# A change to a kernel

A Trainium2 kernel in raw Bass. Each change is traced through the code before it is run; then its result is given, and at the end why.

## The inputs

From the reference program:

~~~python
kernel_name = 'mk_decoder_postln_d4_seqx_r8_cb5e9e'
~~~

The reference program's inputs, by name, type and shape:

~~~text
x: float32 [32, 128, 128]
ctx_768: float32 [32, 77, 96]
mask_BxS_bf1: bool [32, 128]
mask_BxS2_bf1: bool [32, 77]
L0_attn_W_Q: float32 [32, 128, 32]
L0_attn_W_K: float32 [32, 128, 32]
L0_attn_W_V: float32 [256, 128, 1]
L0_attn_W_O: float32 [256, 1, 128]
L0_attn_b_Q: float32 [32, 32]
L0_attn_b_K: float32 [32, 32]
L0_attn_b_V: float32 [256, 1]
L0_attn_virtual_k: float32 [16, 32, 32]
L0_attn_virtual_v: float32 [16, 256, 1]
L0_xattn_Wq: float32 [128, 512]
L0_xattn_Wk: float32 [96, 512]
L0_xattn_Wv: float32 [96, 512]
L0_xattn_Wo: float32 [512, 128]
L0_xattn_bo: float32 [128]
L0_ffn_norm_scale: float32 [128]
L0_ffn_gate_w: float32 [128, 8]
L0_ffn_gate_b: float32 [8]
L0_ffn_mlp1_w: float32 [8, 128, 512]
L0_ffn_mlp1_b: float32 [8, 512]
L0_ffn_mlp2_w: float32 [8, 256, 128]
L0_ffn_mlp2_b: float32 [8, 128]
L1_attn_Wq: float32 [128, 128]
L1_attn_bq: float32 [128]
L1_attn_Wk: float32 [128, 128]
L1_attn_bk: float32 [128]
L1_attn_Wv: float32 [128, 128]
L1_attn_bv: float32 [128]
L1_attn_Wo: float32 [128, 128]
L1_attn_bo: float32 [128]
L1_xattn_w_q: float32 [128, 128]
L1_xattn_b_q: float32 [128]
L1_xattn_w_k: float32 [96, 128]
L1_xattn_b_k: float32 [128]
L1_xattn_w_v: float32 [96, 128]
L1_xattn_b_v: float32 [128]
L1_xattn_w_o: float32 [128, 128]
L1_xattn_b_o: float32 [128]
L1_ffn_router_w: float32 [128, 8]
L1_ffn_w1: float32 [8, 128, 128]
L1_ffn_w2: float32 [8, 128, 128]
L1_ffn_shared_gate_up: float32 [128, 256]
L1_ffn_shared_down: float32 [128, 128]
L1_ffn_shared_gate_w: float32 [128, 1]
L2_attn_Wq: float32 [128, 1024]
L2_attn_Wk: float32 [128, 1024]
L2_attn_Wv: float32 [128, 1024]
L2_attn_Wg: float32 [128, 1024]
L2_attn_bg: float32 [1024]
L2_attn_Wo: float32 [1024, 128]
L2_attn_ln1_w: float32 [128]
L2_attn_ln1_b: float32 [128]
L2_attn_ln2_w: float32 [128]
L2_attn_ln2_b: float32 [128]
L2_attn_W1: float32 [128, 512]
L2_attn_b1: float32 [512]
L2_attn_W2: float32 [512, 128]
L2_attn_b2: float32 [128]
L2_xattn_Wq: float32 [128, 128]
L2_xattn_Wk: float32 [96, 128]
L2_xattn_Wv: float32 [96, 128]
L2_xattn_W_film_in: float32 [128, 256]
L2_xattn_b_film_in: float32 [256]
L2_xattn_W_film_out: float32 [128, 256]
L2_xattn_b_film_out: float32 [256]
L2_xattn_g_norm_in: float32 [128]
L2_xattn_b_norm_in: float32 [128]
L2_xattn_g_norm_out: float32 [128]
L2_xattn_b_norm_out: float32 [128]
L2_xattn_g_ffn: float32 [128]
L2_xattn_b_ffn: float32 [128]
L2_xattn_W1: float32 [128, 512]
L2_xattn_b1: float32 [512]
L2_xattn_W2: float32 [512, 128]
L2_xattn_b2: float32 [128]
L2_xattn_log_dt: float32 [128]
L2_xattn_A_re: float32 [128, 64]
L2_xattn_A_im: float32 [128, 64]
L2_xattn_C_re: float32 [128, 64]
L2_xattn_C_im: float32 [128, 64]
L2_xattn_D_skip: float32 [128]
L2_xattn_mod_gate: float32 []
L2_ffn_Wg: float32 [128, 8]
L2_ffn_W1: float32 [8, 128, 512]
L2_ffn_b1: float32 [8, 512]
L2_ffn_W2: float32 [8, 512, 128]
L2_ffn_b2: float32 [8, 128]
L3_attn_Wq: float32 [128, 128]
L3_attn_bq: float32 [128]
L3_attn_Wk: float32 [128, 128]
L3_attn_bk: float32 [128]
L3_attn_Wv: float32 [128, 128]
L3_attn_bv: float32 [128]
L3_xattn_Wq: float32 [128, 128]
L3_xattn_bq: float32 [128]
L3_xattn_Wk: float32 [128, 96]
L3_xattn_bk: float32 [128]
L3_xattn_Wv: float32 [128, 96]
L3_xattn_bv: float32 [128]
L3_xattn_Wo: float32 [128, 128]
L3_xattn_bo: float32 [128]
L3_ffn_scale: float32 [128]
L3_ffn_centroids: float32 [8, 128]
L3_ffn_up_w: float32 [8, 128, 512]
L3_ffn_down_w: float32 [8, 256, 128]
~~~

## The kernel

This version passes the check below. Parts that the changes do not touch are left out, as marked.

~~~python
import math
from collections import namedtuple
from contextlib import ExitStack, contextmanager
import concourse.bass as bass
from concourse import mybir
ACT = mybir.ActivationFunctionType
ALU = mybir.AluOpType
AXX = mybir.AxisListType.X
F32 = mybir.dt.float32
U8 = mybir.dt.uint8
BF16 = mybir.dt.bfloat16
B_ALL = 32
P = 128
NB = 8
GB = 4
NG = NB // GB
GT = GB * P
# ... lines 18 to 22 left out
def sublayer(nc, names):
    with ExitStack() as ctx:
        sems = {}
        nums = []
        for n in names.split():
            h = ctx.enter_context(nc.semaphore(f"{n}_{nc.next_id()}"))
            sems[n] = h
            nums.append(h.num)
        yield namedtuple("Semaphores", sems)(**sems), ctx
# ... lines 32 to 39 left out
def bc(ap, shape):
    return ap.broadcast_to(shape)
def pe_transpose4(nc, tiles, bank, ident):
    for j, t in enumerate(tiles):
        ins = nc.tensor.transpose(bank[:, j * P:(j + 1) * P], t, ident)
# ... lines 45 to 48 left out
        ins = nc.vector.bn_stats(st[:, b, :], src[:, b, :])
# ... lines 50 to 52 left out
        ins = nc.vector.bn_aggr(mv[:, b, :], st[:, b, :])
    ins.then_inc(s.ln_var, 1)
def dve_ln_apply(nc, dve, E, s, k, src, dst, scale=None, shift=None):
# ... lines 56 to 60 left out
        ins = nc.vector.tensor_scalar(dst[:, b, :], src[:, b, :], mv[:, b, 0:1], rstd[:, b:b + 1],
                                      ALU.subtract, ALU.mult)
# ... lines 63 to 65 left out
        ins = nc.vector.tensor_tensor(dst, dst, bc(scale.unsqueeze(1), [P, GB, P]), ALU.mult)
        ins.then_inc(s.ln_core, 1)
        dve.wait_ge(s.ln_core, 2 * k + 2)
        ins = nc.vector.tensor_tensor(dst, dst, bc(shift.unsqueeze(1), [P, GB, P]), ALU.add)
    return ins
def dve_layernorm(nc, dve, E, s, k, src, dst, scale=None, shift=None):
# ... lines 72 to 88 left out
        ins = nc.vector.tensor_scalar(dst[:, b, :], src[:, b, :], mv[:, b, 0:1], rstd[:, b:b + 1], ALU.subtract, ALU.mult)
# ... lines 90 to 101 left out
def alloc_common(nc, ctx, E):
    def t(n, s, d=F32):
        return ctx.enter_context(nc.sbuf_tensor(n, s, d))
    E.x_all = t("x_res", [P, B_ALL, P]); E.ctx_all = t("ctx_T", [DC, B_ALL, L])
    E.vmask_all = t("vmask8", [P, B_ALL, L], U8); E.tmask_all = t("tmask8", [P, B_ALL], U8)
    E.act_warm = t("act_warm", [P, 1])
    E.ln_stats = [t(f"ln_stats{i}", [P, GB, 6]) for i in range(8)]
    E.ln_mv = [t(f"ln_mv{i}", [P, GB, 2]) for i in range(8)]
    E.ln_std = [t(f"ln_std{i}", [P, GB]) for i in range(8)]
    E.ln_rstd = [t(f"ln_rstd{i}", [P, GB]) for i in range(8)]
    E.ps = ctx.enter_context(nc.psum_tensor("banks", [P, 8, 512], F32))
    def scratch(c):
        return lambda n, s: c.enter_context(nc.sbuf_tensor(f"{n}_{nc.next_id()}", s, F32))
    E.scratch = scratch
def l0_attn(nc, E):
    W, PS = E.w, E.ps
    NB = B_ALL
    H, D, DV, VK = 32, 32, 8, 16
    K = P + VK
    BV = H * 32
    SHIFT = [p if p % 16 >= 8 else p + 8 for p in range(32)]
    NJ = H * D // P
    NR = H // 8
    N = NB * NR
    PB = 2
    NP = NB // PB
    PTOK = PB * P
    NPR = PB * NR
    HALVES = NB * 2
    SCALE = float(D) ** -0.5
    TAKE = [["X"], ["K0", "Q0"], ["K1"], ["V", "Q1"], ["K2"], ["Q2"], ["K3"], ["Q3"]]
    FIRST = ["X", "K0", "Q0", "V", "K1", "Q1", "K2", "Q2", "K3", "Q3"]
    def due(n):
        return [(item, n // NPR + 1) for item in TAKE[n % NPR]] if n // NPR + 1 < NP else []
    with sublayer(nc, "cst vkc one xt_ps xt kq_ps raw flip0 flip1 cosm sinm rot v_ps v s_ps mx sub_a sub ex pt_ps pt z_ps shuf lnz rz zt o_ps res" + LN) as (s, ctx):
        sb = E.scratch(ctx)
        XT = sb("XT", [P, 2, PTOK])
        QT = sb("QT", [P, 2, NJ, PTOK]); KT = sb("KT", [P, 2, NJ, PB, K])
        RAW = sb("RAW", [P, 2, 2, 2, PTOK]); FL = sb("FL", [P, 2, 2, 2, PTOK])
        VZ = sb("VZ", [P, 2, PB * BV + 16])
# ... lines 142 to 184 stand in the diff
                        ins.then_inc(s.xt_ps, 1)
                    elif item == "V":
                        for b in range(PB):
                            ins = nc.tensor.matmul(bank[:, b * 256:(b + 1) * 256], XT[:, p % 2, b * P:(b + 1) * P], W.wv, start=True, stop=True)
                        ins.then_inc(s.v_ps, 1)
                    else:
                        if item == "K0":
                            pe.wait_ge(s.xt, p + 1)
                        w = W.wk if item[0] == "K" else W.wq
                        for jj in range(2):
                            j = 2 * int(item[1]) + jj
                            ins = nc.tensor.matmul(bank[:, jj * PTOK:(jj + 1) * PTOK], w[:, j * P:(j + 1) * P], XT[:, p % 2, :], start=True, stop=True)
                        ins.then_inc(s.kq_ps, 1)
                def scores(n):
                    p, t, r = n // NPR, n // NR, n % NR
                    b = t % PB
                    if b == 0:
# ... lines 202 to 237 stand in the diff
                                               start=False, stop=a == 1)
                    if a == 1:
                        ins.then_inc(s.z_ps, 1)
                def project(t):
                    pe.wait_ge(s.zt, 2 * t + 2)
                    for r in range(NR):
                        ins = nc.tensor.matmul(o_of(t), ZT[:, (2 * t + r // 2) % 4, r % 2, :], W.wo[:, r, :], start=r == 0, stop=r == NR - 1)
# ... lines 245 to 264 stand in the diff
                        mix(n - 2, 0)
                        mix(n - 2, 1)
            @block.sync
            def _(sp):
                for q in range(NP * NR):
                    sp.wait_ge(s.raw, 2 * q + 2)
# ... lines 271 to 276 left out
                for f in flips:
                    sp.wait_ge(f, 128 * (NP * NR // 2))
            @block.scalar
            def _(act):
                nc.scalar.preload_act_table_set(EXP_LN)
# ... lines 282 to 288 stand in the diff
                            act.wait_ge(s.kq_ps, 8 * (p - 1))
                            act.wait_ge(s.v_ps, p - 1)
                        nc.scalar.copy(XT[:, p % 2, :], bank[:, 0:PTOK]).then_inc(s.xt, 1)
                        return
                    r, a = int(item[1]), int(item[0] == "Q")
                    q = NR * p + r
# ... lines 295 to 299 left out
                    for jj in range(2):
                        ins = nc.scalar.activation(RAW[:, q % 2, a, jj, :], bank[:, jj * PTOK:(jj + 1) * PTOK], ACT.Identity,
                                                   bias=bias[:, 2 * r + jj:2 * r + jj + 1])
                    ins.then_inc(s.raw, 1)
                def invert(m):
                    act.wait_ge(s.shuf, m + 1)
# ... lines 306 to 333 stand in the diff
            def _(pool):
                for p in range(2):
                    nc.gpsimd.tensor_copy(KT[:, p, :, :, P:K], bc(W.vk.unsqueeze(2), [P, NJ, PB, VK])).then_inc(s.vkc, 1)
                nc.gpsimd.memset(VZ[:], 0.0).then_inc(s.one, 1)
                pool.wait_ge(s.one, 1)
                for p in range(2):
                    nc.gpsimd.memset(VZ[:, p, 0:PB * BV].rearrange("p (h e) -> p h e", e=32)[:, :, 24:32], 1.0).then_inc(s.one, 1)
                for q in range(NP * NR):
                    p, r = q // NR, q % NR
                    pool.wait_ge(s.raw, 2 * q + 2)
                    if p >= 2:
                        pool.wait_ge(s.s_ps, NPR * (p - 1))
# ... lines 346 to 348 left out
                        nc.gpsimd.tensor_tensor(outs[a], RAW[:, q % 2, a].rearrange("p j (b q) -> p (j b) q", b=PB),
                                                bc(E.cos.unsqueeze(1), [P, 4, P]), ALU.mult).then_inc(s.cosm, 1)
                    pool.wait_ge(s.cosm, 2 * q + 2)
                    pool.wait_ge(s.sinm, q + 1)
                    for a in range(2):
# ... lines 354 to 360 stand in the diff
                    if p == 0:
                        dve.wait_ge(s.one, 3)
# ... lines 363 to 369 stand in the diff
                    f = FL[:, q % 2].rearrange("p a j (b q) -> p (a j b) q", b=PB)
                    nc.vector.tensor_tensor(f, f, bc(E.sin.unsqueeze(1), [P, 8, P]), ALU.mult).then_inc(s.sinm, 1)
                def residual(t):
                    if t >= NB:
                        return
                    dve.wait_ge(s.o_ps, t + 1)
                    nc.vector.tensor_tensor(E.x[:, t, :], o_of(t), E.x[:, t, :], ALU.add).then_inc(s.res, 1)
                def softmax_in(n):
                    sc = PS[:, 0:4, 0:2 * K].rearrange("p i (a k) -> p i a k", k=K)
                    dve.wait_ge(s.s_ps, n + 1)
                    nc.vector.tensor_reduce(MX[:, n % 2], sc, AXX, ALU.max).then_inc(s.mx, 1)
                    if n >= 2 * NR and n % NR == 0:
                        residual(n // NR - 2)
# ... lines 383 to 391 stand in the diff
                    for h, done in ((0, s.sub_a), (2, s.sub)):
                        nc.vector.tensor_tensor(main[:, h:h + 2], sc[:, h:h + 2, :, 0:P], bc(MX[:, n % 2, h:h + 2].unsqueeze(3), [P, 2, 2, P]),
# ... lines 394 to 405 stand in the diff
                        turn(n)
                    if n < N:
# ... lines 408 to 420 stand in the diff
                        dve.wait_ge(s.res, GB * (g + 1))
                        dve_ln_stats(nc, dve, E, s, g, grp(E.x, g))
                    if n >= GB * NR + 7 and (n - GB * NR - 7) % (GB * NR) == 0:
                        g = (n - GB * NR - 7) // (GB * NR)
                        dve_ln_scale(nc, dve, E, s, g, grp(E.x, g), grp(E.x, g))
def l0_xattn(nc, E, prefetch=()):
    W, PS = E.w, E.ps
    H, D = 8, 64
    NJ = H * D // P
# ... lines 430 to 433 left out
    with sublayer(nc, "xt_ps xt u_ps ua ud vz pz rb s_ps mx sub ex sm rz nm pt_ps pt zt_ps zt o_ps res w_ld" + LN) as (s, ctx):
        sb = E.scratch(ctx)
        QT = sb("QT", [P, NJ, NB * P]); KT = sb("KT", [P, NJ, NB, 2, L]); VA = sb("VA", [P, NB, H * D])
        MX = sb("MX", [P, 2, H]); SM = sb("SM", [P, 3, H, L]); SU = sb("SU", [P, 2, H]); RZ = sb("RZ", [P, 2, H])
        PT = sb("PT", [P, 2, H, P]); ZT = sb("ZT", [P, 2, NJ * P])
# ... lines 439 to 454 left out
        with nc.Block() as block:
# ... lines 456 to 462 left out
            def _(pe):
                for g in range(NG):
                    pe_transpose4(nc, [E.x[:, g * GB + b, :] for b in range(GB)], PS[:, 4 + g, :], E.ident).then_inc(s.xt_ps, 1)
# ... lines 466 to 479 left out
                def scores(t):
                    if t >= 2:
                        pe.wait_ge(s.sub, t - 1)
# ... lines 483 to 486 left out
                def transposes(t):
                    pe.wait_ge(s.nm, t + 1)
                    for a in range(2):
                        k = 2 * t + a
                        if k >= 2:
                            pe.wait_ge(s.pt, k - 1)
                        for h in range(4):
                            ins = nc.tensor.transpose(PS[0:L, 4 + a, h * P:(h + 1) * P], SM[:, t % 3, 4 * a + h, :], E.ident)
                        ins.then_inc(s.pt_ps, 1)
                def mix(t):
                    if t >= 1:
                        pe.wait_ge(s.zt, t)
                    for a in range(2):
                        pe.wait_ge(s.pt, 2 * t + a + 1)
# ... lines 501 to 504 left out
                def project(t):
                    pe.wait_ge(s.zt, t + 1)
                    if t >= 1:
                        pe.wait_ge(s.res, t)
                    for j in range(NJ):
                        ins = nc.tensor.matmul(PS[:, 7, 0:P], ZT[:, t % 2, j * P:(j + 1) * P], W.wo[:, j, :], start=j == 0, stop=j == NJ - 1)
                    ins.then_inc(s.o_ps, 1)
# ... lines 512 to 521 left out
            def _(act):
                act_table(nc, E, ACT.Exp)
                for g in range(NG):
                    act.wait_ge(s.xt_ps, g + 1)
                    nc.scalar.copy(E.xt[:, g * GT:(g + 1) * GT], PS[:, 4 + g, :]).then_inc(s.xt, 1)
# ... lines 527 to 534 left out
                for i in range(NB + 2):
                    t = i - 2
                    if t >= 0:
                        for a in range(2):
                            act.wait_ge(s.pt_ps, 2 * t + a + 1)
                            if a == 0 and t >= 2:
                                act.wait_ge(s.zt_ps, t - 1)
                            nc.scalar.copy(PT[0:L, t % 2, 4 * a:4 * a + 4, :].rearrange("p h q -> p (h q)"), PS[0:L, 4 + a, :]).then_inc(s.pt, 1)
                    if i < NB:
                        act.wait_ge(s.sub, i + 1)
                        nc.scalar.activation(SM[:, i % 3], SM[:, i % 3], ACT.Exp, scale=float(D) ** -0.5).then_inc(s.ex, 1)
                    if i == NB - 1:
                        act_layernorm(nc, act, E, s, 0)
                    if t >= 0:
# ... lines 549 to 551 left out
                        nc.scalar.copy(ZT[:, t % 2, :], PS[:, 6, :]).then_inc(s.zt, 1)
                act_layernorm(nc, act, E, s, 1)
            @block.gpsimd
            def _(pool):
                nc.gpsimd.memset(VA[:], 0.0).then_inc(s.vz, 1)
                nc.gpsimd.memset(PT[:], 0.0).then_inc(s.pz, 1)
                nc.gpsimd.tensor_tensor(XB[:], E.x[:], bc(W.bo.unsqueeze(1), [P, NB, P]), ALU.add).then_inc(s.rb, 1)
                for t in range(NB):
                    pool.wait_ge(s.rz, t + 1)
                    nc.gpsimd.tensor_tensor(SM[:, t % 3], SM[:, t % 3], bc(RZ[:, t % 2, :].unsqueeze(2), [P, H, L]), ALU.mult).then_inc(s.nm, 1)
            @block.vector
            def _(dve):
# ... lines 564 to 572 left out
                for i in range(NB + 3):
                    if i < NB:
# ... lines 575 to 578 left out
                        if i >= 3:
                            dve.wait_ge(s.pt_ps, 2 * (i - 2))
                        nc.vector.tensor_tensor(SM[:, i % 3].rearrange("p (a h) l -> p a h l", a=2), sc,
                                                bc(MX[:, i % 2, :].rearrange("p (a h) -> p a h", a=2).unsqueeze(3), [P, 2, 4, L]),
                                                ALU.subtract).then_inc(s.sub, 1)
                    if i >= 3:
# ... lines 585 to 588 left out
                        nc.vector.tensor_tensor(XB[:, t, :], PS[:, 7, 0:P], XB[:, t, :], ALU.add).then_inc(s.res, 1)
                        if t == GB - 1:
                            dve.wait_ge(s.res, GB)
# ... lines 592 to 594 left out
                    if i < NB:
                        dve.wait_ge(s.ex, i + 1)
                        nc.vector.tensor_reduce(SU[:, i % 2, :], SM[:, i % 3], AXX, ALU.add).then_inc(s.sm, 1)
# ... lines 598 to 600 left out
                        nc.vector.reciprocal(RZ[:, i % 2, :], SU[:, i % 2, :]).then_inc(s.rz, 1)
                dve.wait_ge(s.res, NB)
# ... lines 603 to 605 left out
def moe(nc, E, kind, prefetch=(), store=None):
    W, PS = E.w, E.ps
    NB = B_ALL
# ... lines 609 to 616 left out
    S = 2 * NL
    units = [(e, 2 * gp + i) for gp in range(NPAIR) for e in range(NL) for i in range(2)]
    U = len(units)
    PB = 2 * GB
# ... lines 621 to 630 left out
    order = ["T0", "T1", "L0"] + (["C0"] if kind == "gated" else [])
# ... lines 632 to 641 left out
    place = {item: k for k, item in enumerate(order)}
    with sublayer(nc, "rm_stats rm_var rm_m2 rm_ms rm_std rm_rstd tn two xt_ps xt cn cn_ps cn_row lg_ps lg lgz m8 m8m rep sel sub ex "
# ... lines 644 to 655 left out
        T1 = sb("T1", [P, 2, GT]); T2 = sb("T2", [P, 2, GT]); T3 = sb("T3", [P, 2, GT])
# ... lines 657 to 664 left out
        def side_free(pe, item):
# ... lines 666 to 668 left out
            before, n = order[k][0], int(order[k][1:])
# ... lines 670 to 679 left out
        with nc.Block() as block:
            @block.tensor
            def _(pe):
                def turn(gp):
                    for g in (2 * gp, 2 * gp + 1):
                        if rms:
                            pe.wait_ge(s.tn, g + 1)
                        side_free(pe, f"T{g}")
                        src = [TN[:, gp % 2, (g % 2) * GB + b, :] for b in range(GB)] if rms else [E.x[:, g * GB + b, :] for b in range(GB)]
                        pe_transpose4(nc, src, side(f"T{g}"), E.ident).then_inc(s.xt_ps, 1)
                def logits(gp):
# ... lines 691 to 696 left out
                    if kind == "gated" and gp == 0:
                        pe.wait_ge(s.cn, 1)
                        side_free(pe, "C0")
                        nc.tensor.matmul(side("C0")[:, 0:NE], HALF[:], CN[:], start=True, stop=True).then_inc(s.cn_ps, 1)
# ... lines 701 to 807 left out
            def _(act):
# ... lines 809 to 822 left out
                def take(gp):
                    for g in (2 * gp, 2 * gp + 1):
# ... lines 825 to 827 left out
                        else:
                            nc.scalar.copy(XT[:, g * GT:(g + 1) * GT], side(f"T{g}")).then_inc(s.xt, 1)
                def soften(gp):
                    act.wait_ge(s.sub, gp + 1)
                    nc.scalar.activation(EX[:], XS[:], ACT.Exp).then_inc(s.ex, 1)
# ... lines 833 to 1182 left out
def routed(nc, E, kind, rows, results, prefetch=(), store=None):
    W, PS = E.w, E.ps
    NB = B_ALL
    NG = NB // GB
    NE = 8
    PB = 2 * GB
    NPAIR = NB // PB
    rms = kind in ("swiglu", "gated")
    K = 1 if kind == "gated" else 2
    NT = K * NB + NE - 1
    hb = {"swiglu": 2, "gelu": 4, "gated": 2}[kind]
    UP = 4 * P
    B1 = 4 if K == 2 else 0
    FIRST = UP + B1
# ... lines 1197 to 1204 left out
    with sublayer(nc, "rm_stats rm_var rm_m2 rm_ms rm_std rm_rstd src xt_ps xt cn cn_ps cn_row lg_ps lg m8 m8m rep sel sub ex selx den rden wt "
# ... lines 1206 to 1211 left out
        G = SRC[:].rearrange("p t k n -> p (t k n)")[:, 0:NG * K * GT].rearrange("p (g k n) -> p g k n", g=NG, k=K)
# ... lines 1213 to 1229 left out
        T1 = sb("T1", [P, 2, 2, P]); T2 = sb("T2", [P, 2, 2, P]); T3 = sb("T3", [P, 2, 2, P])
# ... lines 1231 to 1248 left out
        def turned(j):
# ... lines 1250 to 1263 left out
        with nc.Block() as block:
            @block.tensor
            def _(pe):
                def turn(gp):
                    for g in (2 * gp, 2 * gp + 1):
                        if rms:
                            pe.wait_ge(s.src, g + 1)
                        if g >= 2:
                            pe.wait_ge(s.xt, g - 1)
                        src = [SRC[:, g * GB + b, 0, 0:P] if rms else E.x[:, g * GB + b, :] for b in range(GB)]
                        pe_transpose4(nc, src, turn_bank(g), E.ident).then_inc(s.xt_ps, 1)
# ... lines 1275 to 1556 left out
            def _(dve):
# ... lines 1558 to 1751 left out
                def combine(g):
# ... lines 1753 to 1756 left out
                    new = G[:, g, 0].rearrange("p (b d) -> p b d", b=GB)
# ... lines 1758 to 1836 left out
    E.moved_before = MOVED + 16 * K * NB
    E.stored_before = [n + 16 * len(range(o, NT, ST)) for o, n in enumerate(SENT)]
# ... lines 1839 to 1842 left out
def l1_attn(nc, E):
    W, PS = E.w, E.ps
    H, D = 16, 8
    NG = B_ALL // GB
    KW = P + 1
    NW = P + H
    with sublayer(nc, "xt_ps xt q_ps k_ps v_ps mq rq kb mk eq ek qf kf v one kv_ps ks kvd n_ps den rz zn zt_ps zt o_ps rb res nb" + LN) as (s, ctx):
        sb = E.scratch(ctx)
        XT = sb("XT", [P, 2, GT]); EQ = sb("EQ", [P, 2, GT]); EK = sb("EK", [P, 2, GT]); KB = sb("KB", [P, 2, GT]); QF = sb("QF", [P, 2, GT]); KF = sb("KF", [P, 2, GT])
        V = sb("V", [P, 2, GB, KW]); KVD = sb("KVD", [P, 2, GB, NW]); KS = sb("KS", [P, 2, GB]); NB_Q = sb("NBQ", [P, 1])
# ... lines 1853 to 1857 left out
        with nc.Block() as block:
            @block.tensor
            def _(pe):
                def turn(g):
                    if g >= 3:
                        pe.wait_ge(s.zt, g - 2)
                    pe_transpose4(nc, [E.x[:, g * GB + b, :] for b in range(GB)], bank_xt, E.ident).then_inc(s.xt_ps, 1)
# ... lines 1865 to 1965 left out
            def _(dve):
# ... lines 1967 to 1998 left out
                def normalise(g):
                    dve.wait_ge(s.n_ps, g + 1)
                    nc.vector.tensor_scalar(DEN[:, g % 2], nd[:, :, :, P:NW], 1e-6, None, ALU.add).then_inc(s.den, 1)
                    dve.wait_ge(s.den, g + 1)
                    nc.vector.reciprocal(RZ[:, g % 2], DEN[:, g % 2]).then_inc(s.rz, 1)
                    dve.wait_ge(s.rz, g + 1)
                    if g >= 2:
                        dve.wait_ge(s.zt_ps, g - 1)
                    for a in range(2):
                        ins = nc.vector.tensor_tensor(ZN[:, g % 2, 2 * a:2 * a + 2, :].rearrange("p b (h d) -> p b h d", d=D),
                                                      nd[:, a, :, 0:P].rearrange("p b (h d) -> p b h d", d=D),
                                                      bc(RZ[:, g % 2, a].unsqueeze(3), [P, 2, H, D]), ALU.mult)
                    ins.then_inc(s.zn, 1)
# ... lines 2012 to 2032 left out
def xattn16(nc, E, prefetch=()):
    W, PS = E.w, E.ps
    NB = B_ALL
    NG = NB // GB
    H, D = 16, 8
# ... lines 2038 to 2041 left out
    with sublayer(nc, "xt_ps xt k_ps k kd v_ps v one q_ps q s_ps mx sub ex sm rz nm pt_ps pt z_ps zt o_ps rb res w_ld" + LN) as (s, ctx):
# ... lines 2043 to 2049 left out
        order = [("X", 0), ("K", 0), ("V", 0), ("Q", 0)]
# ... lines 2051 to 2055 left out
        place = {item: k for k, item in enumerate(order)}
        def bank_of(kind, n):
            return PS[:, 4 + place[kind, n] % 2, :]
        def bank_free(pe, kind, n):
            k = place[kind, n] - 2
            if k >= 0:
                before, m = order[k]
                pe.wait_ge({"T": s.pt, "X": s.xt, "K": s.k, "V": s.v, "Q": s.q}[before], m + 1)
        def z_of(t):
            return PS[:, 6 + t % 2, 0:P]
# ... lines 2066 to 2070 left out
        with nc.Block() as block:
            @block.tensor
            def _(pe):
                def unit(g, u):
                    kind = "XKVQ"[u]
                    bank = bank_of(kind, g)
# ... lines 2077 to 2100 left out
                def weights_T(t, a):
                    k = 4 * t + a
                    if a == 0:
                        pe.wait_ge(s.nm, t + 1)
                    bank_free(pe, "T", k)
                    for c in range(4):
                        ins = nc.tensor.transpose(bank_of("T", k)[0:L, c * P:(c + 1) * P], SM[:, t % 3, 4 * c + a, :], E.ident)
                    ins.then_inc(s.pt_ps, 1)
# ... lines 2109 to 2121 left out
                def project(t):
                    pe.wait_ge(s.zt, t + 1)
                    nc.tensor.matmul(o_of(t), ZT[:, t % 2, :], W.wo, start=True, stop=True).then_inc(s.o_ps, 1)
# ... lines 2125 to 2146 left out
            def _(act):
                nc.scalar.preload_act_table_set(EXP_LN)
                def unit(g, u):
                    bank = bank_of("XKVQ"[u], g)
# ... lines 2151 to 2190 left out
            def _(pool):
                nc.gpsimd.memset(VZ[:], 0.0)
                nc.gpsimd.memset(ZERO[:], 0.0).then_inc(s.one, 1)
                def normalise(t):
                    pool.wait_ge(s.rz, t + 1)
                    nc.gpsimd.tensor_tensor(SM[:, t % 3], SM[:, t % 3], bc(RZ[:, t % 2, :].unsqueeze(2), [P, H, L]), ALU.mult).then_inc(s.nm, 1)
# ... lines 2197 to 2264 left out
def gla(nc, E):
    W, PS = E.w, E.ps
    NG = B_ALL // GB
    D, C, NJ = 64, 64, 8
    HD = 2 * NJ * D
    HALF = NJ * D
# ... lines 2271 to 2594 left out
def l2_tail(nc, E, A, M, u_dram, fo_dram):
    PS = E.ps
    NG = B_ALL // GB
    H, D, TOP = 4, 32, 32
# ... lines 2599 to 2610 left out
    place = {u: k for k, u in enumerate(units)}
    def bank(n, t):
        return PS[:, 4 + place[n, t] % 4, :]
    with sublayer(nc, "st_a var_a ln_a rs_a nm_a xn st_o var_o ln_o rs_o nm_o ex_ st_i var_i ln_i rs_i nm_i xi "
# ... lines 2615 to 2655 left out
        with nc.Block() as block:
# ... lines 2657 to 2667 left out
            def _(pe):
# ... lines 2669 to 2718 left out
                def turn(g):
                    o = begin("TX", g)
                    pe.wait_ge(s.xn, g + 1)
                    pe_transpose4(nc, [XN[:, b, :] for b in range(GB)], o, E.ident).then_inc(s.tx, 1)
# ... lines 2723 to 2940 left out
def s4d_kernel(nc, E, k_dram, prefetch=()):
    W, PS = E.w, E.ps
    NA, NJ = 8, 16
# ... lines 2944 to 2946 left out
    with sublayer(nc, "dt dta ph0 ph kk kr r1 r2 rc er era si q1 q2 q3 q4 q5 q6 sin1 exp1 prod pq z m1 m2 g0 g k_ps ks0 ks1 zero k_st w_ld") as (s, ctx):
# ... lines 2948 to 2951 left out
        NR_ = sb("NR", [P, P]); NI = sb("NI", [P, P]); T = [sb(f"T{i}", [P, P]) for i in range(7)]
        DCR = sb("DCR", [P, P]); DCI = sb("DCI", [P, P]); PC = sb("PC", [P, P]); QC = sb("QC", [P, P])
        Z = sb("Z", [P, 2, HD, NJ]); G = sb("G", [P, 2, HD, NA]); M = sb("M", [P, 2, HD, NA])
        KS = sb("KS", [NA, P, NJ]); ZERO = sb("ZERO", [P, P])
# ... lines 2956 to 3094 left out
    PS = E.ps
# ... lines 3096 to 3166 left out
def l2_close(nc, E, fo_dram, prefetch):
    W, PS = E.w, E.ps
# ... lines 3169 to 3171 left out
    place = {u: k for k, u in enumerate(units)}
    def bank(n, t):
# ... lines 3174 to 3176 left out
    with sublayer(nc, "in0 in1 in2 fb m1 m2 st_a var_a ln_a rs_a nm_a xn tx xt h_ps hid y_ps rb xb res st_o var_o ln_o rs_o nm_o po g1 g2 "
# ... lines 3178 to 3185 left out
        with nc.Block() as block:
# ... lines 3187 to 3196 left out
            def _(pe):
                def begin(n, t):
                    k = place[n, t] - 6
                    if k >= 0:
                        before, m = units[k]
# ... lines 3202 to 3283 left out
            def _(dve):
# ... lines 3285 to 3307 left out
                def residual(g):
# ... lines 3309 to 3311 left out
                    nc.vector.tensor_tensor(x, x, y_bank(g).rearrange("p (b d) -> p b d", b=GB), ALU.add).then_inc(s.res, 1)
                    dve.wait_ge(s.res, g + 1)
# ... lines 3314 to 3343 left out
def l3_attn(nc, E):
    W, PS = E.w, E.ps
    NG = B_ALL // GB
    AW = P + 1
    with sublayer(nc, "xt_ps xt q_ps q k_ps k v_ps v one s_ps mx sub ex pt_ps pt z_ps rz res" + LN) as (s, ctx):
# ... lines 3349 to 3353 left out
        with nc.Block() as block:
            @block.tensor
            def _(pe):
                def scores(g):
                    pe.wait_ge(s.q, g + 1)
                    pe.wait_ge(s.k, g + 1)
                    if g:
                        pe.wait_ge(s.sub, g)
# ... lines 3362 to 3365 left out
                def turn(g):
                    if g:
                        pe.wait_ge(s.xt, g)
                    pe_transpose4(nc, [E.x[:, g * GB + b, :] for b in range(GB)], bank_x, E.ident).then_inc(s.xt_ps, 1)
                def turn_weights(g):
                    pe.wait_ge(s.ex, g + 1)
                    if g:
                        pe.wait_ge(s.pt, g)
                    pe_transpose4(nc, [SM[:, g % 2, b, :] for b in range(GB)], bank_t, E.ident).then_inc(s.pt_ps, 1)
                def project(g):
                    x = XT[:, g % 2, :]
                    pe.wait_ge(s.xt, g + 1)
                    if g:
                        pe.wait_ge(s.q, g)
                    nc.tensor.matmul(bank_q, W.wq, x, start=True, stop=True).then_inc(s.q_ps, 1)
                    if g:
                        pe.wait_ge(s.k, g)
                    nc.tensor.matmul(bank_k, W.wk, x, start=True, stop=True).then_inc(s.k_ps, 1)
                    if g:
                        pe.wait_ge(s.v, g)
                    for b in range(GB):
                        ins = nc.tensor.matmul(bank_v[:, b * P:(b + 1) * P], x[:, b * P:(b + 1) * P], W.wv, start=True, stop=True)
                    ins.then_inc(s.v_ps, 1)
                def mix(g):
                    pe.wait_ge(s.pt, g + 1)
                    pe.wait_ge(s.v, g + 1)
                    if g:
                        pe.wait_ge(s.res, g)
# ... lines 3394 to 3408 left out
            def _(act):
                nc.scalar.preload_act_table_set(EXP_LN)
                for i in range(-1, NG + 2):
                    g = i + 1
                    if g < NG:
# ... lines 3414 to 3416 left out
                        nc.scalar.copy(XT[:, g % 2, :], bank_x).then_inc(s.xt, 1)
                    if 1 <= i <= NG:
                        t = i - 1
                        act.wait_ge(s.pt_ps, t + 1)
                        if t >= 2:
                            act.wait_ge(s.z_ps, t - 1)
                        nc.scalar.copy(PT[:, t % 2].rearrange("p b q -> p (b q)"), bank_t).then_inc(s.pt, 1)
# ... lines 3424 to 3430 left out
                    if 0 <= i < NG:
                        act.wait_ge(s.sub, i + 1)
                        nc.scalar.activation(SM[:, i % 2], SM[:, i % 2], ACT.Exp, scale=float(P) ** -0.5).then_inc(s.ex, 1)
# ... lines 3434 to 3439 left out
            def _(dve):
# ... lines 3441 to 3448 left out
                def softmax_in(g):
# ... lines 3450 to 3453 left out
                    if g >= 2:
                        dve.wait_ge(s.pt_ps, g - 1)
                    nc.vector.tensor_tensor(SM[:, g % 2], sc, bc(MX[:, g % 2, :].unsqueeze(2), [P, GB, P]), ALU.subtract).then_inc(s.sub, 1)
                def residual(g):
                    dve.wait_ge(s.z_ps, g + 1)
                    nc.vector.reciprocal(RZ[:, g % 2, :].rearrange("p (a b) -> p a b", a=2), zs[:, :, :, P]).then_inc(s.rz, 1)
# ... lines 3460 to 3463 left out
                    ins.then_inc(s.res, 1)
                for i in range(-1, NG + 2):
# ... lines 3466 to 3471 left out
                    if 1 <= i <= NG:
                        residual(i - 1)
                        dve.wait_ge(s.res, i)
                        dve_ln_stats(nc, dve, E, s, i - 1, grp(E.x, i - 1))
PASSES = B_ALL // NB
REGION = 14212
# ... lines 3478 to 3496 left out
def decoder(nc, dram, out):
    with ExitStack() as top:
        E = Environment()
        E.weights = {}
        alloc_common(nc, top, E)
        E.moved = top.enter_context(nc.semaphore("moved"))
        E.stored = [top.enter_context(nc.semaphore(f"stored{o}")) for o in range(4)]
        E.moved_before, E.stored_before = 0, [0] * 4
# ... lines 3505 to 3516 left out
        def place(layers, at, end=REGION, own=None, own_keys=()):
# ... lines 3518 to 3547 left out
        E.ident, E.ones_row, E.eps5, E.eps6, E.one = c["ident"], c["ones_row"], c["eps5"], c["eps6"], c["one"]
        E.ln2_20, E.headmask, E.flip, E.mask4 = c["ln2_20"], c["headmask"], c["flip"], c["mask4"]
        E.before, E.ebase, E.tileno, E.part, E.rowno = c["before"], c["ebase"], c["tileno"], c["part"], c["rowno"]
        c, later = consts(top, "a_")
        E.blockmask = c["blockmask"]
        E.gla_sum, E.gla_after, E.gla_upto, E.gla_tril = c["gla_sum"], c["gla_after"], c["gla_upto"], c["gla_tril"]
# ... lines 3554 to 3595 left out
        nothing = lambda i: {}
# ... lines 3597 to 3601 left out
        E.r_all = region[:, RESID:RESID + B_ALL * P].rearrange("p (b d) -> p b d", b=B_ALL)
        run("l2_attn", gla)
        l2_tail(nc, E, E.weights["l2_attn"], E.weights["l2_mix"], u_dram, fo_dram)
        E.y_all = region[:, REGION - B_ALL * P:REGION].rearrange("p (b d) -> p b d", b=B_ALL)
# ... lines 3606 to 3612 left out
def layout(i):
    import numpy as np
    col = lambda v: v.reshape(-1, 1)
    row = lambda v: v.reshape(1, -1)
# ... lines 3617 to 3628 left out
    heads = np.array([8 * r + 4 * a + h for r in range(4) for h in range(4) for a in range(2)])
# ... lines 3630 to 3682 left out
    d["zeros"] = np.zeros((ZROWS, ROW), np.float32)
    return {k: np.ascontiguousarray(a) for k, a in d.items()} | shape_constants()
def shape_constants():
    import numpy as np
    f = np.float32
    p, q = np.arange(P)[:, None], np.arange(P)[None]
    full = lambda v: np.full((P, 1), v, f)
    c = {"c_ident": np.eye(P, dtype=f), "c_ones_row": np.ones((1, P), f), "c_eps5": full(1e-5), "c_eps6": full(1e-6),
         "c_one": full(1), "c_ln2_20": full(20 * np.log(2)),
         "c_headmask": (p // 8 == np.arange(16)[None]).astype(f), "a_blockmask": (p // 8 == q // 8).astype(f),
         "k_times": np.broadcast_to(np.concatenate([np.arange(16), np.arange(0, P, 16), np.arange(0, P, 16)]).astype(f), (P, 32)).copy(),
         "k_phase": np.where(np.concatenate([np.broadcast_to(p < 64, (P, 16)), np.ones((P, 8), bool), np.zeros((P, 8), bool)], 1), np.pi / 2, 0).astype(f)}
    c["c_before"] = (p < q).astype(f)
    c["c_ebase"] = np.broadcast_to(np.arange(8) * (B_ALL * P), (P, 8)).astype(f)
    c["c_tileno"] = np.broadcast_to(np.arange(2 * B_ALL + 8, dtype=f), (P, 2 * B_ALL + 8)).copy()
    c["c_part"] = p.astype(f)
    c["c_rowno"] = (p[:, :, None] * B_ALL + np.arange(B_ALL)[None, :, None] + B_ALL * P * np.arange(2)[None, None]).astype(f)
    c["c_mask4"] = ((p // 8) % 4 == np.arange(4)[None]).astype(f)
    c["c_flip"] = np.eye(P, dtype=f)[::-1].copy()
    freq = f(10000.0) ** (np.arange(16, dtype=f) / f(16))
    angle = np.arange(P, dtype=f)[None] / np.concatenate([freq, freq])[:, None]
# ... lines 3704 to 3710 stand in the diff
    upto = p % 64 <= np.arange(64)[None]
    c["a_gla_upto"] = (upto / -64.0).astype(f)
    c["a_gla_tril"] = upto.astype(f)
    return c
def kernel(**inputs):
# ... lines 3716 to 3728 left out
~~~

## The check

Each version is built for the chip and then run in the instruction-level simulator with its race detector on. The run must end, and the outputs must be finite and agree with the reference within bounds. A version can fail by a data race, a semaphore race, a deadlock, NaN or inf, wrong values, a read of memory that it has not written, or a refusal by the build. The simulator fills memory that was never written with NaN and refuses most reads of bytes that still belong to an earlier tile.

## Change 1, to the kernel above

~~~diff
--- before.py
+++ after.py
@@ -142,43 +142,34 @@
         SM = sb("SM", [P, 3, 9, P]); MX = sb("MX", [P, 2, 4, 2])
         PT = sb("PT", [P, 2, 9, P])
         RZ = sb("RZ", [P, 2, 2, P]); ZT = sb("ZT", [P, 4, 2, P])
-        MASK = ctx.enter_context(nc.sbuf_tensor(f"maskb_{nc.next_id()}", [P, 2, K], BF16))
+        MASK = ctx.enter_context(nc.sbuf_tensor(f"maskb_{nc.next_id()}", [P, 2, 2, K], BF16))
         IDB = ctx.enter_context(nc.sbuf_tensor(f"identb_{nc.next_id()}", [P, P], BF16))
         flips = (s.flip0, s.flip1)
-        order = [(item, 0) for item in FIRST]
-        for n in range(N + 2):
-            if n >= 2:
-                order += [("T0", n - 2), ("T1", n - 2), ("T2", n - 2)]
-            order += due(n)
-        place = {item: k for k, item in enumerate(order)}
-        def ring(item, n):
-            return PS[:, 4 + place[item, n] % 2, :]
-        def ring_free(pe, item, n):
-            k = place[item, n] - 2
-            if k < 0:
-                return
-            before, m = order[k]
-            if before[0] == "T":
-                pe.wait_ge(s.pt, 3 * m + int(before[1]) + 1)
-            elif before == "X":
-                pe.wait_ge(s.xt, m + 1)
-            elif before == "V":
-                pe.wait_ge(s.v, m + 1)
+        HALF = (slice(0, 64), slice(64, 128))
+        def bank_of(item, p):
+            if p == 0:
+                return PS[:, 4 + FIRST.index(item) % 2, :]
+            return PS[:, 4 if [row for row in TAKE if item in row][0].index(item) else 7, :]
+        def taken(pe, item, p):
+            if item == "X":
+                pe.wait_ge(s.xt, p + 1)
+            elif item == "V":
+                pe.wait_ge(s.v, p + 1)
             else:
-                pe.wait_ge(s.raw, 8 * m + 2 * int(before[1]) + (before[0] == "Q") + 1)
-        def z_of(m):
-            return PS[:, 6 + m % 2, 0:2 * P].rearrange("p (r q) -> p r q", r=2)
+                pe.wait_ge(s.raw, 8 * p + 2 * int(item[1]) + (item[0] == "Q") + 1)
+        turned = PS[:, 4:6, :].rearrange("p r (h q) -> p h r q", q=64)
+        turned_vk = PS[:, 7, 0:P]
+        z_bank = PS[:, 6, 0:2 * P].rearrange("p (r q) -> p r q", r=2)
         def value_window(p, b, r, i, a):
             at = b * BV + 32 * (8 * r + 2 * i + a) + 16 * (1 - a)
             return VZ[:, p % 2, at:at + 32]
         def o_of(t):
-            return PS[:, 0, 384:384 + P]
+            return PS[:, 5, 0:P]
         with nc.Block() as block:
             @block.tensor
             def _(pe):
                 def produce(item, p):
-                    bank = ring(item, p)
-                    ring_free(pe, item, p)
+                    bank = bank_of(item, p)
                     if item == "X":
                         for b in range(PB):
                             ins = nc.tensor.transpose(bank[:, b * P:(b + 1) * P], E.x[:, p * PB + b, :], E.ident)
@@ -202,36 +193,44 @@
                         pe.wait_ge(s.rot, 2 * (NR * p + r + 1))
                     if n >= 1:
                         pe.wait_ge(s.sub_a, n)
-                    if n >= 2 * NR and n % NR == 0:
-                        project(n // NR - 2)
                     for i in range(4):
                         if i == 2 and n >= 1:
                             pe.wait_ge(s.sub, n)
-                        nc.tensor.matmul(PS[:, i, 0:2 * K], IDB[:], MASK[:].rearrange("p a k -> p (a k)"), start=True, stop=False)
+                        at = HALF[i % 2]
+                        for late in range(2):
+                            nc.tensor.matmul(PS[HALF[late], i, 0:2 * K], IDB[at, at], MASK[at, late].rearrange("p a k -> p (a k)"), start=True, stop=False)
                     for jj in range(2):
                         j = 2 * r + jj
                         for i in range(4):
                             ins = nc.tensor.matmul(PS[:, i, jj * K:(jj + 1) * K], QT[32 * i:32 * (i + 1), p % 2, j, b * P:(b + 1) * P],
                                                    KT[32 * i:32 * (i + 1), p % 2, j, b, :], start=False, stop=jj == 1)
                     ins.then_inc(s.s_ps, 1)
-                def weights_T(n, c):
-                    item = f"T{c}"
-                    if c == 0:
-                        pe.wait_ge(s.ex, n + 1)
-                    ring_free(pe, item, n)
-                    for q in range(3):
-                        ins = nc.tensor.transpose(ring(item, n)[:, q * P:(q + 1) * P], SM[:, n % 3, 3 * c + q, :], E.ident)
+                def weights_T(n):
+                    pe.wait_ge(s.ex, n + 1)
+                    if n >= 1:
+                        pe.wait_ge(s.pt, 2 * n)
+                    if n + 1 >= 2 * NR and (n + 1) % NR == 0:
+                        pe.wait_ge(s.res, (n + 1) // NR - 1)
+                    new = due(n + 1) if n >= 1 else [(item, 0) for item in FIRST] + due(0) + due(1)
+                    for item, p in new[1:]:
+                        taken(pe, item, p)
+                    for k in range(8):
+                        for r in range(2):
+                            ins = nc.tensor.transpose(turned[:, k, r, :], SM[HALF[r], n % 3, 1 + k, :], E.ident[HALF[r], HALF[r]])
                     ins.then_inc(s.pt_ps, 1)
+                    for item, p in new[:1]:
+                        taken(pe, item, p)
+                    nc.tensor.transpose(turned_vk, SM[:, n % 3, 0, :], E.ident).then_inc(s.pt_ps, 1)
                 def mix(n, a):
                     r, t, m = n % NR, n // NR, n // 2
                     p, b = t // PB, t % PB
-                    z = z_of(m)[:, r % 2]
-                    pe.wait_ge(s.pt, 3 * n + 2 + a)
+                    z = z_bank[:, r % 2]
                     if a == 0:
+                        pe.wait_ge(s.pt, 2 * n + 2)
                         if n % NPR == 0:
                             pe.wait_ge(s.v, p + 1)
-                        if n % 2 == 0 and m >= 2:
-                            pe.wait_ge(s.zt, m - 1)
+                        if n % 2 == 0 and m >= 1:
+                            pe.wait_ge(s.zt, m)
                         nc.tensor.matmul(z, W.vv[:, r, :], PT[:, n % 2, 0, :], start=True, stop=False)
                     for i in range(4):
                         ins = nc.tensor.matmul(z[32 * i:32 * (i + 1)], value_window(p, b, r, i, a), PT[:, n % 2, 1 + 4 * a + i, :],
@@ -245,20 +244,22 @@
                     ins.then_inc(s.o_ps, 1)
                 pe.wait_ge(s.cst, 1)
                 pe.wait_ge(s.vkc, 2)
-                for item in FIRST:
+                for k, item in enumerate(FIRST):
+                    if k >= 2:
+                        taken(pe, FIRST[k - 2], 0)
                     produce(item, 0)
                 for n in range(N + NR + 1):
                     live = 2 <= n < N + 2
                     if live:
-                        weights_T(n - 2, 0)
-                        weights_T(n - 2, 1)
+                        weights_T(n - 2)
                     if n < N:
                         scores(n)
-                    elif n % NR == 0:
-                        pe.wait_ge(s.sub, N)
+                    if live:
+                        pe.wait_ge(s.pt, 2 * (n - 2) + 2)
+                    elif n < 2:
+                        taken(pe, FIRST[-1], 0)
+                    if n >= 2 * NR and n % NR == 0:
                         project(n // NR - 2)
-                    if live:
-                        weights_T(n - 2, 2)
                     for item, p in due(n):
                         produce(item, p)
                     if live:
@@ -282,7 +283,7 @@
                 def take(item, p):
                     if item == "V":
                         return
-                    bank = ring(item, p)
+                    bank = bank_of(item, p)
                     if item == "X":
                         act.wait_ge(s.xt_ps, p + 1)
                         if p >= 2:
@@ -306,28 +307,26 @@
                     nc.scalar.activation(RZ[:, m % 2], RZ[:, m % 2], ACT.Ln).then_inc(s.lnz, 1)
                     act.wait_ge(s.lnz, m + 1)
                     nc.scalar.activation(RZ[:, m % 2], RZ[:, m % 2], ACT.Exp, scale=-1.0).then_inc(s.rz, 1)
-                def weights(k):
-                    n, c = k // 3, k % 3
-                    act.wait_ge(s.pt_ps, k + 1)
-                    if c == 0 and n >= 2:
+                def weights(n):
+                    act.wait_ge(s.pt_ps, 2 * n + 1)
+                    if n >= 2:
                         act.wait_ge(s.z_ps, n - 1)
-                    nc.scalar.copy(PT[:, n % 2, 3 * c:3 * c + 3, :].rearrange("p h q -> p (h q)"), ring(f"T{c}", n)[:, 0:3 * P]).then_inc(s.pt, 1)
+                    nc.scalar.copy(PT[:, n % 2, 1:9, :].rearrange("p h (r q) -> p h r q", r=2), turned).then_inc(s.pt, 1)
+                    act.wait_ge(s.pt_ps, 2 * n + 2)
+                    nc.scalar.copy(PT[:, n % 2, 0, :], turned_vk).then_inc(s.pt, 1)
                 for item in FIRST:
                     take(item, 0)
                 for n in range(N + 8):
                     live = 2 <= n < N + 2
                     if live:
-                        weights(3 * (n - 2))
-                        weights(3 * (n - 2) + 1)
+                        weights(n - 2)
+                    if n >= 4 and n % 2 == 0 and (n - 4) // 2 < HALVES:
+                        invert((n - 4) // 2)
                     if 1 <= n <= N:
                         act.wait_ge(s.sub, n)
                         nc.scalar.activation(SM[:, (n - 1) % 3], SM[:, (n - 1) % 3], ACT.Exp, scale=SCALE).then_inc(s.ex, 1)
-                    if live:
-                        weights(3 * (n - 2) + 2)
                     for item, p in due(n):
                         take(item, p)
-                    if n >= 3 and n % 2 == 1 and (n - 3) // 2 < HALVES:
-                        invert((n - 3) // 2)
                     if n >= GB * NR + 6 and (n - GB * NR - 6) % (GB * NR) == 0:
                         act_rstd(nc, act, E, s, (n - GB * NR - 6) // (GB * NR))
             @block.gpsimd
@@ -354,7 +353,8 @@
                         nc.gpsimd.tensor_tensor(outs[a], outs[a], FL[:, q % 2, a].rearrange("p j (b q) -> p (j b) q", b=PB), ALU.add).then_inc(s.rot, 1)
             @block.vector
             def _(dve):
-                nc.vector.tensor_copy(MASK[:], bc(E.causal.unsqueeze(1), [P, 2, K]))
+                for a in range(2):
+                    nc.vector.tensor_copy(MASK[:, :, a], E.causal)
                 nc.vector.tensor_copy(IDB[:], E.ident).then_inc(s.cst, 1)
                 def values(p):
                     dve.wait_ge(s.v_ps, p + 1)
@@ -363,7 +363,7 @@
                     if p >= 2:
                         dve.wait_ge(s.z_ps, NPR * (p - 1))
                     nc.vector.tensor_tensor(VZ[:, p % 2, 0:PB * BV].rearrange("p (b h e) -> p b h e", b=PB, e=32)[:, :, :, 16:24],
-                                            ring("V", p).rearrange("p (b h d) -> p b h d", b=PB, d=DV),
+                                            bank_of("V", p).rearrange("p (b h d) -> p b h d", b=PB, d=DV),
                                             bc(W.bv.rearrange("p (h d) -> p h d", d=DV).unsqueeze(1), [P, PB, H, DV]), ALU.add).then_inc(s.v, 1)
                 def turn(q):
                     dve.wait_ge(flips[q % 2], 128 * (q // 2 + 1))
@@ -383,9 +383,11 @@
                     for item, p in due(n):
                         if item == "V":
                             values(p)
+                    if n >= 4 and n % 2 == 0:
+                        normalise((n - 4) // 2)
                     dve.wait_ge(s.mx, n + 1)
                     if n >= 3:
-                        dve.wait_ge(s.pt_ps, 3 * (n - 2))
+                        dve.wait_ge(s.pt_ps, 2 * (n - 2))
                     nc.vector.tensor_tensor(SM[:, n % 3, 0, :].rearrange("p (i a k) -> p i a k", i=4, a=2), sc[:, :, :, P:K],
                                             bc(MX[:, n % 2].unsqueeze(3), [P, 4, 2, VK]), ALU.subtract)
                     main = SM[:, n % 3, 1:9, :].rearrange("p (a i) k -> p i a k", a=2)
@@ -394,12 +396,12 @@
                                                 ALU.subtract).then_inc(done, 1)
                 def spread(m):
                     dve.wait_ge(s.z_ps, 2 * m + 2)
-                    nc.vector.stream_shuffle(RZ[:, m % 2], z_of(m), SHIFT).then_inc(s.shuf, 1)
+                    nc.vector.stream_shuffle(RZ[:, m % 2], z_bank, SHIFT).then_inc(s.shuf, 1)
                 def normalise(m):
                     dve.wait_ge(s.rz, m + 1)
                     if m >= 4:
                         dve.wait_ge(s.o_ps, m // 2 - 1)
-                    nc.vector.tensor_tensor(ZT[:, m % 4], z_of(m), RZ[:, m % 2], ALU.mult).then_inc(s.zt, 1)
+                    nc.vector.tensor_tensor(ZT[:, m % 4], z_bank, RZ[:, m % 2], ALU.mult).then_inc(s.zt, 1)
                 values(0)
                 for n in range(N + 8):
                     if n < NR:
@@ -408,13 +410,13 @@
                         softmax_in(n)
                     elif n % NR == 0:
                         residual(n // NR - 2)
-                    if n >= 4 and n % 2 == 0 and (n - 4) // 2 < HALVES:
+                    if n >= N and n % 2 == 0 and (n - 4) // 2 < HALVES:
                         normalise((n - 4) // 2)
                     if n >= 3 and n % 2 == 1 and (n - 3) // 2 < HALVES:
                         spread((n - 3) // 2)
-                    if n // NPR + 1 < NP and n % NPR in (3, 5, 6):
-                        turn(NR * (n // NPR + 1) + (3, 5, 6).index(n % NPR))
-                    if n >= NPR and n // NPR < NP and n % NPR == 0:
+                    if n // NPR + 1 < NP and n % NPR in (3, 5, 7):
+                        turn(NR * (n // NPR + 1) + (3, 5, 7).index(n % NPR))
+                    if n >= NPR and n // NPR < NP and n % NPR == 1:
                         turn(NR * (n // NPR) + 3)
                     if n >= GB * NR + 5 and (n - GB * NR - 5) % (GB * NR) == 0:
                         g = (n - GB * NR - 5) // (GB * NR)
@@ -3704,7 +3706,7 @@
     sign = np.where(np.arange(32) < 16, -1, 1)[:, None]
     c["f_cos"] = np.tile(np.cos(angle), (4, 1)).astype(f)
     c["f_sin"] = np.tile(np.sin(angle) * sign, (4, 1)).astype(f)
-    c["f_causal"] = np.where(np.arange(P + 16)[None] <= p + 16, 0, -1e30).astype(f)
+    c["f_causal"] = np.where(np.arange(P + 16)[None, None] <= p[:, :, None] % 64 + 64 * np.arange(2)[None, :, None] + 16, 0, -1e30).astype(f)
     same = p // 64 == q // 64
     c["a_gla_sum"] = -(same & np.where(q < 64, p > q, p <= q)).astype(f)
     c["a_gla_after"] = (same & (p > q)).astype(f)
~~~

### Trace

1. Hunks in order.
 - `MASK` becomes [P, 2, 2, K] bf16. The ring (`order`, `place`, `ring`, `ring_free`) gives way to `bank_of` and `taken`. `turned` is banks 4-5, `turned_vk` bank 7, `z_bank` bank 6 alone, `o_of` bank 5.
 - `scores`: the mask goes in by 64-row matmuls, and the project call is gone. `weights_T` is one call: sixteen 64-row transposes plus one full one, two `pt_ps` increments. `mix` waits on `pt` 2n+2 and `zt` m.
 - PE main loop: a `taken` in the FIRST loop, a `pt` wait, and project after it.
 - ACT: `take` uses `bank_of`; `weights(n)` makes two copies; `invert` moves to even n, before the Exp.
 - DVE: two `MASK` copies, `values` from `bank_of`, `normalise` inside `softmax_in`, a `pt_ps` wait of 2(n-2), turns at n%8 in (3,5,7) and 1.
 - `f_causal` becomes [P, 2, 144].

2. Constants: NR=4, NPR=8, N=128, NP=16, HALVES=64, K=144. In `4 if ... .index(item) else 7`, index 0 is false, so the first item of a TAKE row goes to bank 7 and the second to bank 4. X, K0, K1, V, K2, Q2, K3, Q3 use bank 7; Q0 and Q1 use bank 4. For p=0, FIRST alternates banks 4 and 5.

3. Is the mask value right? `p % 64 + 64*late + 16` at partition p makes both partition halves hold the row for query 64*late + p%64. `IDB[at, at]` is a 64x64 identity, and output `PS[HALF[late], i, 0:288]` receives query 64*late+m at partition 64*late+m. The free size 288 fits a bank. start=True clears quadrants 0-1 for late=0 and 2-3 for late=1, so neither clears the other. The two `MASK` copies precede the IDB copy that increments `cst`, on the in-order VectorE queue.

4. Can row tiles collide in a score bank? Bank 1 gets its mask from rows 64-127 but its QK product from rows 32-63; bank 2 gets rows 0-63 then 64-95. The Trainium skill's TensorE page states that matmuls start and end in program order. QK i=0 uses rows 0-31, so it follows the bank 2 mask on rows 0-63. Bank 1's mask was issued earlier and ends no later. QK i=1 and i=2 start after QK i=0. Bank 0 and bank 3 masks share rows with their QK.

5. Transposes: in [64,128], identity [64,64], out [128,64]. `turned[:, k, r, :]` puts r in bank 4+r, so rows 0-63 write bank 4 only and rows 64-127 bank 5 only. No bank is shared by two row tiles. The last of the sixteen carries `pt_ps`, and program-order completion covers the rest. ACT copies `turned` [P,8,2,64] into `PT[:, n%2, 1:9]` split as (r q): q index 64r+q, correct. Slot 0 comes from `turned_vk`. All nine slots are written before `mix` at pt 2n+2.

6. First trips on PE. FIRST: k waits for FIRST[k-2], which is the same bank. Q3 (k=9) needs Q2 taken, raw 6; Q3's RAW slot needs turn(0), which DVE does before softmax_in(0). K3 needs turn(0) too; PE issues scores(0) before `taken(FIRST[-1], 0)`. No cycle.
 n=0: X1 into fresh bank 7. n=1: K0 into bank 7 after `xt` 2; Q0 into bank 4, where K3 was taken (raw 8 covers 7).
 n=2: weights_T(0) waits for every new[1:] item, raw up to 10 and v 1, then writes banks 4 and 5. Bank 7's K0 is covered by raw 10. scores(2), then pt 2, then K1 into bank 7, then mix(0).

7. Later trips: does `weights_T` wait for the right item first? At loop 4, weights_T(2) uses due(3) = [V, Q1]. Q1 (bank 4, raw 12) is waited on before the turned write; V (bank 7, v 2) before the vk write. `values(1)` sits in softmax_in(3), after produce V at PE loop 3, itself after pt 4, which needs only ACT's weights(1). Single-item rows leave new[1:] empty, and their bank 7 is waited on before vk. Productions follow pt 2(n-2)+2, so turned and vk are already copied out.

8. Bank 5 and project. Loop 8: project(0) follows pt 14 and waits for zt 2, given by normalise(1) at DVE n=6. residual(0) in softmax_in(8) waits for o_ps 1; ACT's weights(6) needs z_ps 5 from loop 6. Loop 9: weights_T(7) waits for res 1 before refilling bank 5. End: loop 128 project(30); loop 129 waits for res 31; loop 132 project(31) waits for zt 64 and range(133) includes it. The old wait for `sub` N went with the move out of bank 0.

9. Single z bank. mix(2m,0) waits for zt m, after both reads of the previous pair. m=1: mix(2) at loop 4 needs normalise(0) in softmax_in(4), which needs s_ps 5 (scores(4) is earlier on PE) and rz 1. invert(0) runs at ACT n=4 after weights(2) and needs shuf 1, from spread(0) at DVE n=3, which needs z_ps 2 from PE loop 3. No cycle. Tail: in-loop m ends at 61 (n=126); n=128 and 130 give 62 and 63; spread(63) is at n=129; invert(63) at ACT n=130.

10. SM reuse: softmax_in(n) waits pt_ps 2(n-2), which counts both increments of weights_T(n-3), the last reader of slot n%3. PT reuse: z_ps n-1 covers mix(n-2). ZT: o_ps m//2-1 covers m-4.

11. Turn timing: turns 4, 5, 6 at n=3, 5, 7 and 7 at n=9. Their raw pairs finish at ACT n=1, 3, 5, 7. RAW reuse: K2 at ACT n=4 follows turn(4) at 3; K3 at 6 follows turn(5); K1 of p=2 at 10 follows turn(7) at 9. scores(11) needs turn(7), done two loops earlier. The last is turn(63) at n=121. The RAW waits themselves are left out.

12. Space and shape: `MASK` and the causal constant grow 576 bytes each per partition. How `f_causal` is placed and viewed as `E.causal` is in left-out lines; `c_rowno` shows three-dimensional constants exist. The total cannot be formed.

13. Weighing: no printed line gives a fault. The riskiest new access is the turned write into banks 4 and 5, shared with Q0/Q1 and with `o_of`; `taken` over new[1:] and the `s.res` wait close it. What remains is the placement of the larger constant and the row-tile order in the score banks. The forecast is a pass.

Verdict before the run: it passes the check (chance of passing: 85 in 100).

### Result

The version passed the check. It also gave the right result on a Trainium2 chip.

## Why change 1 passed

A near version failed with a data race:

~~~text
PsumBankConflict: PSUM bank conflict (core 0): DVE READ(banks) and the earlier PE WRITE(banks) both use PSUM bank 6, partitions 0-31, and nothing orders them: the earlier instruction is PE instruction #285 and engine DVE is only synchronized with PE instructions through #278.
Prior Instruction I-750 :  PE Matmult out=[dt.float32@banks_set+3520:[[4096, 128], [1, 64]]] in=[dt.float32@sb_c_ident_set:[[128, 64], [1, 64]], dt.float32@SM_546_set+3328:[[3456, 64], [1, 128]]] start_tensor_calc=True stop_tensor_calc=True is_transpose=True tile_size=(64, 128) tile_position=(0, 0) 
[cut]
~~~

From that version to this one (the hunks that bear on the fault; 6 others are left out):

~~~diff
--- before.py
+++ after.py
@@ -159,10 +158,7 @@
             else:
                 pe.wait_ge(s.raw, 8 * p + 2 * int(item[1]) + (item[0] == "Q") + 1)
-        def turned_weights(heads):
-            if heads is EARLY:
-                return PS[:, 4:6, 0:64 * 5].rearrange("p r (h q) -> p h r q", q=64)
-            return PS[:, 6:8, 256:512].rearrange("p r (h q) -> p h r q", q=64)
-        def z_of(m):
-            return PS[:, 6 + m % 2, 0:2 * P].rearrange("p (r q) -> p r q", r=2)
+        turned = PS[:, 4:6, :].rearrange("p r (h q) -> p h r q", q=64)
+        turned_vk = PS[:, 7, 0:P]
+        z_bank = PS[:, 6, 0:2 * P].rearrange("p (r q) -> p r q", r=2)
         def value_window(p, b, r, i, a):
             at = b * BV + 32 * (8 * r + 2 * i + a) + 16 * (1 - a)
@@ -210,29 +206,30 @@
                                                    KT[32 * i:32 * (i + 1), p % 2, j, b, :], start=False, stop=jj == 1)
                     ins.then_inc(s.s_ps, 1)
-                def weights_T(n, heads):
-                    if heads is LATE:
-                        pe.wait_ge(s.ex, n + 1)
-                        if n >= 1:
-                            pe.wait_ge(s.pt, 2 * n - 1)
-                    else:
-                        if n >= 1:
-                            pe.wait_ge(s.pt, 2 * n)
-                        for item, p in due(n + 1) if n + 1 < N + 2 else []:
-                            taken(pe, item, p)
-                    out = turned_weights(heads)
-                    for k, h in enumerate(heads):
+                def weights_T(n):
+                    pe.wait_ge(s.ex, n + 1)
+                    if n >= 1:
+                        pe.wait_ge(s.pt, 2 * n)
+                    if n + 1 >= 2 * NR and (n + 1) % NR == 0:
+                        pe.wait_ge(s.res, (n + 1) // NR - 1)
+                    new = due(n + 1) if n >= 1 else [(item, 0) for item in FIRST] + due(0) + due(1)
+                    for item, p in new[1:]:
+                        taken(pe, item, p)
+                    for k in range(8):
                         for r in range(2):
-                            ins = nc.tensor.transpose(out[:, k, r, :], SM[HALF[r], n % 3, h, :], E.ident[HALF[r], HALF[r]])
+                            ins = nc.tensor.transpose(turned[:, k, r, :], SM[HALF[r], n % 3, 1 + k, :], E.ident[HALF[r], HALF[r]])
                     ins.then_inc(s.pt_ps, 1)
+                    for item, p in new[:1]:
+                        taken(pe, item, p)
+                    nc.tensor.transpose(turned_vk, SM[:, n % 3, 0, :], E.ident).then_inc(s.pt_ps, 1)
                 def mix(n, a):
                     r, t, m = n % NR, n // NR, n // 2
                     p, b = t // PB, t % PB
-                    z = z_of(m)[:, r % 2]
+                    z = z_bank[:, r % 2]
                     if a == 0:
                         pe.wait_ge(s.pt, 2 * n + 2)
                         if n % NPR == 0:
                             pe.wait_ge(s.v, p + 1)
-                        if n % 2 == 0 and m >= 2:
-                            pe.wait_ge(s.zt, m - 1)
+                        if n % 2 == 0 and m >= 1:
+                            pe.wait_ge(s.zt, m)
                         nc.tensor.matmul(z, W.vv[:, r, :], PT[:, n % 2, 0, :], start=True, stop=False)
                     for i in range(4):
@@ -399,10 +397,10 @@
                 def spread(m):
                     dve.wait_ge(s.z_ps, 2 * m + 2)
-                    nc.vector.stream_shuffle(RZ[:, m % 2], z_of(m), SHIFT).then_inc(s.shuf, 1)
+                    nc.vector.stream_shuffle(RZ[:, m % 2], z_bank, SHIFT).then_inc(s.shuf, 1)
                 def normalise(m):
                     dve.wait_ge(s.rz, m + 1)
                     if m >= 4:
                         dve.wait_ge(s.o_ps, m // 2 - 1)
-                    nc.vector.tensor_tensor(ZT[:, m % 4], z_of(m), RZ[:, m % 2], ALU.mult).then_inc(s.zt, 1)
+                    nc.vector.tensor_tensor(ZT[:, m % 4], z_bank, RZ[:, m % 2], ALU.mult).then_inc(s.zt, 1)
                 values(0)
                 for n in range(N + 8):
~~~

The tight resource is PSUM, shared by bank. Here the transposes write only banks 4 and 5 (`turned = PS[:, 4:6, :]`) and bank 7 (`turned_vk`). VectorE reads z only in bank 6 (`z_bank`). The one PE writer of bank 6, `mix`, waits with `pe.wait_ge(s.zt, m)` until `normalise(m - 1)`, and so the `spread` before it in the VectorE queue, has read the previous pair.

The near version put the LATE transposes in `PS[:, 6:8, 256:512]`, beside `z_of(m)` in columns 0 to 255 of the same banks. Its LATE branch waited only on `s.ex` and `s.pt`, and neither follows the VectorE reads of the latest z pair.

The message's offset 3520 is bank 6, column 448, which is `k` = 3. The input offset 3328 is SM slot 2, head 8. So the write is the last `r` = 0 transpose of a LATE call, likely `weights_T(2, LATE)`. The DVE read is likely `spread(0)` or `normalise(0)`; the message does not name it. The columns are disjoint, but the message counts the bank and partitions 0-31. The PSUM page likewise says that two engines on one bank and quadrant collide, whichever bytes they touch.

The trace in hindsight. The forecast was right. In step 9 the zt m wait closes the reuse of the single z bank. Step 1 had set turned, z and vk in separate banks, but no step tested the transposes against VectorE's z reads, which is where the near version broke. Step 13 ranked banks 4 and 5 as riskiest instead. The result settles the placement of the larger `f_causal` and the RAW waits, both in left-out lines (steps 11 and 12). The row-tile order of step 4 was inferred from program order. The simulator raised nothing there, and the chip gave the right result.

To carry over. When a change moves PE output to other PSUM banks, list per bank every engine that reads or writes it and the wait between each pair. Disjoint columns of one bank do not separate PE from VectorE.
